# Pacing of the embedding gathers on the Pool queue: filler memsets replaced by a bounded window of outstanding gathers

A Trainium2 kernel in raw Bass, reviewed for correctness before it was run.

## The reference

~~~python
import numpy as np
import jax
import jax.numpy as jnp
def _softmax(x, axis=-1):
    return jax.nn.softmax(x, axis=axis)
def _gelu(x):
    return jax.nn.gelu(x, approximate=True)
def _silu(x):
    return jax.nn.silu(x)
def _sigmoid(x):
    return jax.nn.sigmoid(x)
def _layernorm(x, axis=-1, eps=1e-05):
    m = jnp.mean(x, axis=axis, keepdims=True)
    v = jnp.var(x, axis=axis, keepdims=True)
    return (x - m) / jnp.sqrt(v + eps)
def _scatter_add(tgt, idx, src, axis=0):
    return tgt.at[idx].add(src)
def _segment_sum(src, seg, n):
    return jax.ops.segment_sum(src, seg, n)
kernel_name = 'mk_rec_standalone_d1_rec_r8_21c91a'
def setup_inputs(seed: int=0):
    np.random.seed(seed)
    _w = jnp.asarray
    def _rec_inputs():
        import jax
        import jax.numpy as jnp
        _rk = jax.random.key(seed)
        r_dense = -0.00338568 + 1.0005 * jax.random.normal(jax.random.fold_in(_rk, 1), (512, 13), jnp.float32)
        r_sparse_idx = jnp.stack([jax.random.randint(jax.random.fold_in(jax.random.fold_in(_rk, 2), 0), (512,), 2, 12500, jnp.int32), jax.random.randint(jax.random.fold_in(jax.random.fold_in(_rk, 2), 1), (512,), 1, 99999, jnp.int32), jax.random.randint(jax.random.fold_in(jax.random.fold_in(_rk, 2), 2), (512,), 0, 12500, jnp.int32), jax.random.randint(jax.random.fold_in(jax.random.fold_in(_rk, 2), 3), (512,), 5, 12500, jnp.int32), jax.random.randint(jax.random.fold_in(jax.random.fold_in(_rk, 2), 4), (512,), 20, 99993, jnp.int32), jax.random.randint(jax.random.fold_in(jax.random.fold_in(_rk, 2), 5), (512,), 0, 99993, jnp.int32), jax.random.randint(jax.random.fold_in(jax.random.fold_in(_rk, 2), 6), (512,), 2, 99999, jnp.int32), jax.random.randint(jax.random.fold_in(jax.random.fold_in(_rk, 2), 7), (512,), 2, 99995, jnp.int32), jax.random.randint(jax.random.fold_in(jax.random.fold_in(_rk, 2), 8), (512,), 0, 99999, jnp.int32), jax.random.randint(jax.random.fold_in(jax.random.fold_in(_rk, 2), 9), (512,), 2, 99986, jnp.int32), jax.random.randint(jax.random.fold_in(jax.random.fold_in(_rk, 2), 10), (512,), 4, 99999, jnp.int32), jax.random.randint(jax.random.fold_in(jax.random.fold_in(_rk, 2), 11), (512,), 15, 99999, jnp.int32), jax.random.randint(jax.random.fold_in(jax.random.fold_in(_rk, 2), 12), (512,), 0, 99989, jnp.int32), jax.random.randint(jax.random.fold_in(jax.random.fold_in(_rk, 2), 13), (512,), 5, 99990, jnp.int32), jax.random.randint(jax.random.fold_in(jax.random.fold_in(_rk, 2), 14), (512,), 2, 99996, jnp.int32), jax.random.randint(jax.random.fold_in(jax.random.fold_in(_rk, 2), 15), (512,), 3, 99994, jnp.int32), jax.random.randint(jax.random.fold_in(jax.random.fold_in(_rk, 2), 16), (512,), 0, 99998, jnp.int32), jax.random.randint(jax.random.fold_in(jax.random.fold_in(_rk, 2), 17), (512,), 13, 99998, jnp.int32), jax.random.randint(jax.random.fold_in(jax.random.fold_in(_rk, 2), 18), (512,), 10, 12498, jnp.int32), jax.random.randint(jax.random.fold_in(jax.random.fold_in(_rk, 2), 19), (512,), 0, 99999, jnp.int32), jax.random.randint(jax.random.fold_in(jax.random.fold_in(_rk, 2), 20), (512,), 0, 99995, jnp.int32), jax.random.randint(jax.random.fold_in(jax.random.fold_in(_rk, 2), 21), (512,), 1, 99998, jnp.int32), jax.random.randint(jax.random.fold_in(jax.random.fold_in(_rk, 2), 22), (512,), 1, 99997, jnp.int32), jax.random.randint(jax.random.fold_in(jax.random.fold_in(_rk, 2), 23), (512,), 2, 99989, jnp.int32), jax.random.randint(jax.random.fold_in(jax.random.fold_in(_rk, 2), 24), (512,), 6, 12500, jnp.int32), jax.random.randint(jax.random.fold_in(jax.random.fold_in(_rk, 2), 25), (512,), 2, 99995, jnp.int32)], axis=1)
        return (r_dense, r_sparse_idx)
    r_dense, r_sparse_idx = _rec_inputs()
    def _L0_rec_setup():
        import jax, jax.numpy as jnp
        import numpy as np
        B, NF, D, V, NDENSE = (2048, 26, 64, 12500, 13)
        key = jax.random.key(seed)
        ks = jax.random.split(key, 16)
        s = 0.05
        return {'dense': jax.random.normal(ks[0], (B, NDENSE), jnp.float32), 'sparse_idx': jax.random.randint(ks[1], (B, NF), 0, V), 'emb_tables': jax.random.normal(ks[2], (NF, V, D), jnp.float32) * s, 'dw1': jax.random.normal(ks[3], (NDENSE, D), jnp.float32) * s, 'db1': jnp.zeros((D,), jnp.float32), 'dw2': jax.random.normal(ks[4], (D, D), jnp.float32) * s, 'db2': jnp.zeros((D,), jnp.float32), 'ow1': jax.random.normal(ks[5], ((NF + 1) * D + NF * (NF + 1) // 2, 512), jnp.float32) * s, 'ob1': jnp.zeros((512,), jnp.float32), 'ow2': jax.random.normal(ks[6], (512, 256), jnp.float32) * s, 'ob2': jnp.zeros((256,), jnp.float32), 'ow3': jax.random.normal(ks[7], (256, 128), jnp.float32) * s, 'ob3': jnp.zeros((128,), jnp.float32), 'ow4': jax.random.normal(ks[8], (128, 1), jnp.float32) * s, 'ob4': jnp.zeros((1,), jnp.float32)}
    _L0_rec_all = _L0_rec_setup()
    _L0_rec_in = {k: v for k, v in _L0_rec_all.items() if k in ('emb_tables', 'dw1', 'db1', 'dw2', 'db2', 'ow1', 'ob1', 'ow2', 'ob2', 'ow3', 'ob3', 'ow4', 'ob4')}
    del _L0_rec_all
    return {'r_dense': r_dense, 'r_sparse_idx': r_sparse_idx, 'L0_rec_emb_tables': _L0_rec_in['emb_tables'], 'L0_rec_dw1': _L0_rec_in['dw1'], 'L0_rec_db1': _L0_rec_in['db1'], 'L0_rec_dw2': _L0_rec_in['dw2'], 'L0_rec_db2': _L0_rec_in['db2'], 'L0_rec_ow1': _L0_rec_in['ow1'], 'L0_rec_ob1': _L0_rec_in['ob1'], 'L0_rec_ow2': _L0_rec_in['ow2'], 'L0_rec_ob2': _L0_rec_in['ob2'], 'L0_rec_ow3': _L0_rec_in['ow3'], 'L0_rec_ob3': _L0_rec_in['ob3'], 'L0_rec_ow4': _L0_rec_in['ow4'], 'L0_rec_ob4': _L0_rec_in['ob4']}
def reference(r_dense, r_sparse_idx, L0_rec_emb_tables, L0_rec_dw1, L0_rec_db1, L0_rec_dw2, L0_rec_db2, L0_rec_ow1, L0_rec_ob1, L0_rec_ow2, L0_rec_ob2, L0_rec_ow3, L0_rec_ob3, L0_rec_ow4, L0_rec_ob4):
    import jax
    import jax.numpy as jnp
    def _L0_rec_ref(dense, sparse_idx, emb_tables, dw1, db1, dw2, db2, ow1, ob1, ow2, ob2, ow3, ob3, ow4, ob4):
        import jax, jax.numpy as jnp
        import numpy as np
        B, NF, D, V, NDENSE = (2048, 26, 64, 12500, 13)
        h = jax.nn.relu(dense @ dw1 + db1)
        dense_emb = jax.nn.relu(h @ dw2 + db2)
        f_ids = jnp.arange(emb_tables.shape[0])[None, :]
        sparse_emb = emb_tables[f_ids, sparse_idx]
        emb = jnp.concatenate([dense_emb[:, None, :], sparse_emb], axis=1)
        inter = jnp.einsum('bfd,bgd->bfg', emb, emb)
        iu0, iu1 = jnp.triu_indices(emb.shape[1], k=1)
        pairs = inter[:, iu0, iu1]
        z = jnp.concatenate([emb.reshape(emb.shape[0], -1), pairs], axis=1)
        z = jax.nn.relu(z @ ow1 + ob1)
        z = jax.nn.relu(z @ ow2 + ob2)
        z = jax.nn.relu(z @ ow3 + ob3)
        return z @ ow4 + ob4
    y = _L0_rec_ref(r_dense, r_sparse_idx, L0_rec_emb_tables, L0_rec_dw1, L0_rec_db1, L0_rec_dw2, L0_rec_db2, L0_rec_ow1, L0_rec_ob1, L0_rec_ow2, L0_rec_ob2, L0_rec_ow3, L0_rec_ob3, L0_rec_ow4, L0_rec_ob4)
    return y
_drawn_inputs = setup_inputs
def setup_inputs(seed=0):
    import zlib
    import numpy as np
    out = dict(_drawn_inputs(seed))
    spreads = {'L0_rec_db1': (0.0, 0.1),
     'L0_rec_db2': (0.0, 0.1),
     'L0_rec_ob1': (0.0, 0.1),
     'L0_rec_ob2': (0.0, 0.1),
     'L0_rec_ob3': (0.0, 0.1)}
    factors = {}
    for name, (base, spread) in spreads.items():
        noise = np.random.default_rng([zlib.crc32(name.encode()), seed]).standard_normal(out[name].shape)
        drawn = base * np.exp(spread * noise) if base else spread * noise
        out[name] = jnp.asarray(drawn.astype(out[name].dtype))
    for name, factor in factors.items():
        out[name] = (out[name] * factor).astype(out[name].dtype)
    return out
~~~

## The kernel before

This version passed the check below.

~~~python
from contextlib import ExitStack
import concourse.bass as bass
from concourse import mybir
B = 512
NF = 26
V = 12500
D = 64
ND = 13
NE = NF + 1
H1, H2, H3 = 512, 256, 128
P = 128
TILES = B // P
LAST = TILES - 1
FIELD_CHUNKS = NF // 2
QUAD = 32
GROUPS = [(0, 4), (4, 8), (8, 12), (12, 13)]
NG = len(GROUPS)
SLOTS = 7
QUAD_SLOTS = [6, 6, 7, 7]
PLACES = 4 * SLOTS
DENSE_PLACE = SLOTS - 1
IDLE_PLACE = 2 * SLOTS - 1
EVEN_PLACE = 2 * SLOTS
ODD_PLACES = [0, 1, 2, 3, 7, 8, 9, 10, 4, 5, 11, 12, 27]
ONES_ROW = PLACES
CHUNKS = FIELD_CHUNKS + SLOTS
W_GROUP = 4
W_GROUPS = CHUNKS // W_GROUP
GROUP = P // 4
HALF = GROUP // 2
EARLY = LAST * P
PACE = 192
HOLDS = [7, 10]
UNPACED_FROM = 18
Z1_STEPS = [(0, 1), (1, 2), (2, 4)]
K1 = H1 // P
LAYER2_STEPS = [[(0, 0)], [(0, 1), (1, 0), (1, 1)], [(0, 2), (0, 3), (1, 2), (1, 3)]]
DENSE_X, DENSE_W1, DENSE_W2, DENSE_B1, DENSE_B2 = 0, B, B + D, B + 2 * D, B + 2 * D + 1
DENSE_COLS = B + 2 * D + 2
IDENT, OW2, OW3 = 0, P, P + 4 * H2
OW4 = OW3 + 2 * H3
OB2, OB3, OB4 = OW4 + 1, OW4 + 3, OW4 + 4
SMALL_COLS = OW4 + 5
F32 = mybir.dt.float32
I32 = mybir.dt.int32
ACT = mybir.ActivationFunctionType
ALU = mybir.AluOpType
def place(field):
    return EVEN_PLACE + field // 2 if field % 2 == 0 else ODD_PLACES[field // 2]
def build(nc, idx, tables, dense_pack, small_pack, w1, out):
    with ExitStack() as ctx:
        def sb(name, shape, dt=F32):
            return ctx.enter_context(nc.sbuf_tensor(name, shape, dt))
        def ps(name, shape):
            return ctx.enter_context(nc.psum_tensor(name, shape, F32))
        def sem(name):
            return ctx.enter_context(nc.semaphore(name))
        idx_raw = sb("idx_raw", [P, TILES, NF], I32)
        idx_wrap = sb("idx_wrap", [P, TILES, NF], I32)
        idx_pos = sb("idx_pos", [P, TILES, NF], I32)
        table_base = sb("table_base", [P, TILES, NF], I32)
        rows = sb("rows", [P, TILES, NF], I32)
        gathered = sb("gathered", [P, TILES, NF, D])
        pace = sb("pace", [P, TILES * NF, PACE], mybir.dt.uint8)
        dense_sb = sb("dense_sb", [D, DENSE_COLS])
        small = sb("small", [P, SMALL_COLS])
        dense_h = sb("dense_h", [D, B])
        dense_emb = sb("dense_emb", [D, B])
        w = sb("w", [P, CHUNKS, H1])
        emb = sb("emb", [P, B, PLACES])
        pairs = sb("pairs", [P, TILES, SLOTS, P])
        z1 = sb("z1", [P, TILES, H1])
        z1t = sb("z1t", [P, K1, B])
        z2t = sb("z2t", [P, H2 // P, B])
        z3t = sb("z3t", [P, B])
        y = sb("y", [1, B])
        ident = small[:, IDENT:IDENT + P]
        ow2 = small[:, OW2:OW2 + 4 * H2].rearrange("p (k n) -> p k n", k=4)
        ow3 = small[:, OW3:OW3 + 2 * H3].rearrange("p (k n) -> p k n", k=2)
        ow4 = small[:, OW4:OW4 + 1]
        turned = [ps(f"turned{i}", [P, 512]) for i in range(2)]
        inter = [ps(f"inter{i}", [P, 512]) for i in range(2)]
        acc = [ps(f"acc{t}", [P, H1]) for t in range(TILES)]
        dense_mm1, dense_mm2 = inter[0][0:D, :], inter[1][0:D, :]
        idx_in = sem("idx_in")
        later_idx_in = sem("later_idx_in")
        base_made = sem("base_made")
        idx_step = sem("idx_step")
        rows_ready = sem("rows_ready")
        rows_done = sem("rows_done")
        dense_in = sem("dense_in")
        small_in = sem("small_in")
        w_in = [sem(f"w_in{i}") for i in range(W_GROUPS)]
        dense_mm = sem("dense_mm")
        dense_act = sem("dense_act")
        ones_set = sem("ones_set")
        group_in = [[sem(f"group_in{t}_{g}") for g in range(NG)] for t in range(TILES)]
        gathers_held = sem("gathers_held")
        group_turned = sem("group_turned")
        kept_act = sem("kept_act")
        kept_dve = sem("kept_dve")
        dense_placed = sem("dense_placed")
        inter_done = sem("inter_done")
        moved_act = sem("moved_act")
        moved_dve = sem("moved_dve")
        acc_done = sem("acc_done")
        z1_done = sem("z1_done")
        z1_turn = sem("z1_turn")
        z1t_done = sem("z1t_done")
        z2_mm = sem("z2_mm")
        z2_act = sem("z2_act")
        z2_dve = sem("z2_dve")
        z3_mm = sem("z3_mm")
        z3_act = sem("z3_act")
        y_mm = sem("y_mm")
        y_done = sem("y_done")
        y_out = sem("y_out")
        block = ctx.enter_context(nc.Block())
        def tile_of(t):
            return slice(t * P, (t + 1) * P)
        def evens(t, g):
            c0, c1 = GROUPS[g]
            return emb[:, tile_of(t), EVEN_PLACE + c0:EVEN_PLACE + c1].rearrange("p b c -> p c b")
        def odds(t, g):
            c0, c1 = GROUPS[g]
            if g == 2:
                return emb[0:D, tile_of(t), 0:2 * SLOTS].rearrange("p b (h s) -> p h s b", s=SLOTS)[:, :, 4:6, :]
            first = ODD_PLACES[c0]
            return emb[0:D, tile_of(t), first:first + c1 - c0].rearrange("p b c -> p c b")
        def turned_odds(g):
            c0, c1 = GROUPS[g]
            bank = turned[g % 2][D:P, 0:(c1 - c0) * P]
            if g == 2:
                return bank.rearrange("p (h s b) -> p h s b", h=2, s=2)
            return bank.rearrange("p (c b) -> p c b", b=P)
        def turned_all(g):
            c0, c1 = GROUPS[g]
            return turned[g % 2][:, 0:(c1 - c0) * P].rearrange("p (c b) -> p c b", b=P)
        def move(copy, t, k, quads):
            for j in quads:
                first = j * GROUP + k * HALF
                for q in range(4):
                    top = QUAD_SLOTS[q]
                    src = inter[k][QUAD * j:QUAD * j + PLACES, 0:HALF * PLACES] \
                        .rearrange("p (n g) -> p g n", g=PLACES)[:, SLOTS * q:SLOTS * q + top, :]
                    last = copy(pairs[QUAD * q:QUAD * q + PLACES, t, 0:top, first:first + HALF], src)
            return last
        def z1_bank(t, step):
            return (inter[0], inter[1], turned[0])[step] if t == LAST else acc[t]
        @block.sync
        def _(sp):
            sp.dma_start(idx_raw[:, 0:1, :], idx[:, 0:1, :]).then_inc(idx_in, 16)
            sp.dma_start(idx_raw[:, 1:TILES, :], idx[:, 1:TILES, :]).then_inc(later_idx_in, 16)
            for g in range(W_GROUPS):
                groups = slice(g * W_GROUP, (g + 1) * W_GROUP)
                sp.dma_start(w[:, groups, :], w1[:, groups, :]).then_inc(w_in[g], 16)
            sp.wait_ge(y_done, 2)
            sp.dma_start(out, y[:]).then_inc(y_out, 16)
            sp.wait_ge(y_out, 16)
        @block.gpsimd
        def _(pool):
            nc.gpsimd.iota(table_base[:], pattern=[[0, TILES], [V, NF]], base=0,
                           channel_multiplier=0).then_inc(base_made, 1)
            pool.wait_ge(rows_ready, 1)
            for t in range(TILES):
                if t == 1:
                    pool.wait_ge(rows_done, 1)
                for g, (c0, c1) in enumerate(GROUPS):
                    for s in range(2 * c0, 2 * c1):
                        held = t > 0 and s in HOLDS
                        pool.indirect_dma_start(
                            out=gathered[:, t, s, :], out_offset=None, in_=tables,
                            in_offset=bass.IndirectOffsetOnAxis(ap=rows[:, t, s:s + 1], axis=0),
                            engine_sem=gathers_held if held else None,
                        ).then_inc(group_in[t][g], 16)
                        if held:
                            pool.wait_ge(inter_done, 2 * (t - 1) + HOLDS.index(s) + 1)
                        elif t < LAST or s < UNPACED_FROM:
                            nc.gpsimd.memset(pace[:, t * NF + s, :], 0)
        @block.tensor
        def _(pe):
            pe.wait_ge(dense_in, 16)
            nc.tensor.matmul(dense_mm1, dense_sb[0:ND, DENSE_W1:DENSE_W1 + D],
                             dense_sb[0:ND, DENSE_X:DENSE_X + B], start=True, stop=True).then_inc(dense_mm, 1)
            pe.wait_ge(dense_act, 1)
            nc.tensor.matmul(dense_mm2, dense_sb[:, DENSE_W2:DENSE_W2 + D],
                             dense_h[:], start=True, stop=True).then_inc(dense_mm, 1)
            pe.wait_ge(small_in, 16)
            def turn(t, g):
                c0, c1 = GROUPS[g]
                pe.wait_ge(group_in[t][g], 2 * (c1 - c0) * 16)
                if g >= 2:
                    kept(t, g - 2)
                elif t:
                    kept(t - 1, g + 2)
                for c in range(c0, c1):
                    mm = nc.tensor.transpose(turned[g % 2][:, (c - c0) * P:(c - c0 + 1) * P],
                                             gathered[:, t, 2 * c:2 * c + 2, :].rearrange("p f d -> p (f d)"), ident)
                if t == LAST and g == NG - 1:
                    moved(t - 1)
                    mm = nc.tensor.transpose(inter[0][:, 0:P],
                                             gathered[:, t, 2 * c0:2 * c0 + 2, :].rearrange("p f d -> p (f d)"), ident)
                mm.then_inc(group_turned, 1)
            def kept(t, g):
                pe.wait_ge(kept_dve if g % 2 else kept_act, t * 2 + g // 2 + 1)
                if t == LAST and g == NG - 1:
                    pe.wait_ge(kept_act, t * 2 + 3)
            def field_products(t, g, chunks=None):
                if t == 0:
                    pe.wait_ge(w_in[g], 16)
                kept(t, g)
                for c in range(*(chunks or GROUPS[g])):
                    nc.tensor.matmul(acc[t][:], emb[:, tile_of(t), place(2 * c)], w[:, c, :],
                                     start=(c == 0), stop=False)
            def interactions(t, k):
                if k == 0:
                    if t == 0:
                        pe.wait_ge(dense_placed, 1)
                    kept(t, 2)
                    kept(t, 3)
                    if t:
                        moved(t - 1)
                if t < LAST:
                    pe.wait_ge(gathers_held, 2 * t + k + 1)
                for n in range(HALF):
                    for j in range(4):
                        b = t * P + j * GROUP + k * HALF + n
                        mm = nc.tensor.matmul(inter[k][QUAD * j:QUAD * j + PLACES, n * PLACES:(n + 1) * PLACES],
                                              emb[0:D, b, :], emb[0:D, b, :], start=True, stop=True)
                mm.then_inc(inter_done, 1)
            def moved(t):
                pe.wait_ge(moved_act, t + 1)
                pe.wait_ge(moved_dve, t + 1)
            def pair_product(t):
                if t == 0:
                    pe.wait_ge(w_in[W_GROUPS - 2], 16)
                    pe.wait_ge(w_in[W_GROUPS - 1], 16)
                moved(t)
                for s in range(SLOTS):
                    mm = nc.tensor.matmul(acc[t][:], pairs[:, t, s, :], w[:, FIELD_CHUNKS + s, :],
                                          start=False, stop=(s == SLOTS - 1))
                mm.then_inc(acc_done, 1)
            def z1_to_features(t, steps):
                for step, (k0, k1) in enumerate(steps):
                    pe.wait_ge(z1_done, t + step + 1)
                    bank = z1_bank(t, step)
                    for k in range(k0, k1):
                        mm = nc.tensor.transpose(bank[:, k * P:(k + 1) * P],
                                                 z1[:, t, k * P:(k + 1) * P], ident)
                    mm.then_inc(z1_turn, 1)
            def layer2(samples, done, steps, banks):
                n = samples.stop - samples.start
                for step, products in enumerate(steps):
                    pe.wait_ge(z1t_done, done + step + 1)
                    for m, k in products:
                        mm = nc.tensor.matmul(banks[m][:, 0:n], ow2[:, k, m * P:(m + 1) * P],
                                              z1t[:, k, samples], start=(k == 0), stop=(k == K1 - 1))
                        if k == K1 - 1:
                            mm.then_inc(z2_mm, 1)
            def layer3(samples, part, bank):
                n = samples.stop - samples.start
                pe.wait_ge(z2_act, part + 1)
                nc.tensor.matmul(bank[:, 0:n], ow3[:, 0, :], z2t[:, 0, samples], start=True, stop=False)
                pe.wait_ge(z2_dve, part + 1)
                nc.tensor.matmul(bank[:, 0:n], ow3[:, 1, :], z2t[:, 1, samples], start=False, stop=True) \
                  .then_inc(z3_mm, 1)
            def layer4(samples, part, bank):
                n = samples.stop - samples.start
                pe.wait_ge(z3_act, part + 1)
                nc.tensor.matmul(bank[0:1, 0:n], ow4, z3t[:, samples], start=True, stop=True).then_inc(y_mm, 1)
            early, late = slice(0, EARLY), slice(EARLY, B)
            at_once = [(0, K1)]
            for t in range(TILES):
                if t:
                    interactions(t - 1, 0)
                turn(t, 0)
                if t:
                    interactions(t - 1, 1)
                field_products(t, 0)
                if t:
                    pair_product(t - 1)
                    z1_to_features(t - 1, at_once)
                turn(t, 1)
                if t < LAST:
                    field_products(t, 1)
                    turn(t, 2)
                    field_products(t, 2)
                    turn(t, 3)
                    field_products(t, 3)
            layer2(early, LAST - 1, [[(m, k) for m in range(2) for k in range(K1)]], (acc[0], acc[1]))
            c0, c1 = GROUPS[1]
            field_products(LAST, 1, (c0, c0 + 1))
            layer3(early, 0, acc[2])
            field_products(LAST, 1, (c0 + 1, c0 + 3))
            turn(LAST, 2)
            layer4(early, 0, acc[0])
            field_products(LAST, 1, (c0 + 3, c1))
            turn(LAST, 3)
            c0, c1 = GROUPS[2]
            interactions(LAST, 0)
            field_products(LAST, 2, (c0, c0 + 2))
            interactions(LAST, 1)
            field_products(LAST, 2, (c0 + 2, c1))
            field_products(LAST, 3)
            pair_product(LAST)
            z1_to_features(LAST, Z1_STEPS)
            layer2(late, LAST, LAYER2_STEPS, (acc[1], acc[2]))
            layer3(late, 1, turned[1])
            layer4(late, 1, inter[0])
        @block.scalar
        def _(act):
            act.dma_start(dense_sb[:], dense_pack).then_inc(dense_in, 16)
            act.dma_start(small[:], small_pack).then_inc(small_in, 16)
            act.wait_ge(dense_in, 16)
            act.wait_ge(dense_mm, 1)
            nc.scalar.activation(dense_h[:], dense_mm1, ACT.Relu,
                                 bias=dense_sb[:, DENSE_B1:DENSE_B1 + 1]).then_inc(dense_act, 1)
            act.wait_ge(dense_mm, 2)
            nc.scalar.activation(dense_emb[:], dense_mm2, ACT.Relu,
                                 bias=dense_sb[:, DENSE_B2:DENSE_B2 + 1]).then_inc(dense_act, 1)
            act.wait_ge(small_in, 16)
            def keep(t, g):
                act.wait_ge(group_turned, t * NG + g + 1)
                nc.scalar.activation(evens(t, g), turned_all(g), ACT.Copy)
                nc.scalar.activation(odds(t, g), turned_odds(g), ACT.Copy).then_inc(kept_act, 1)
            def moves(t, k):
                act.wait_ge(inter_done, t * 2 + k + 1)
                last = move(lambda dst, src: nc.scalar.activation(dst, src, ACT.Copy), t, k, (0, 1))
                if k == 1:
                    last.then_inc(moved_act, 1)
            def z1_relu(t, steps):
                act.wait_ge(acc_done, t + 1)
                for k0, k1 in steps:
                    nc.scalar.activation(z1[:, t, k0 * P:k1 * P], acc[t][:, k0 * P:k1 * P], ACT.Relu).then_inc(z1_done, 1)
            def z2_relu(samples, part, bank):
                act.wait_ge(z2_mm, part * 2 + 1)
                nc.scalar.activation(z2t[:, 0, samples], bank[:, 0:samples.stop - samples.start], ACT.Relu,
                                     bias=small[:, OB2:OB2 + 1]).then_inc(z2_act, 1)
            def z3_relu(samples, part, bank):
                act.wait_ge(z3_mm, part + 1)
                nc.scalar.activation(z3t[:, samples], bank[:, 0:samples.stop - samples.start], ACT.Relu,
                                     bias=small[:, OB3:OB3 + 1]).then_inc(z3_act, 1)
            act.wait_ge(ones_set, 2)
            act.wait_ge(dense_act, 2)
            nc.scalar.activation(emb[0:D, :, DENSE_PLACE], dense_emb[:], ACT.Copy)
            nc.scalar.activation(pairs[0:D, :, SLOTS - 1, :], dense_emb[:].rearrange("p (t b) -> p t b", b=P),
                                 ACT.Copy).then_inc(dense_placed, 1)
            early, late = slice(0, EARLY), slice(EARLY, B)
            at_once = [(0, K1)]
            for t in range(TILES):
                if t:
                    moves(t - 1, 0)
                keep(t, 0)
                if t:
                    moves(t - 1, 1)
                    z1_relu(t - 1, at_once)
                if t == LAST:
                    z2_relu(early, 0, acc[0])
                    z3_relu(early, 0, acc[2])
                keep(t, 2)
            act.wait_ge(group_turned, TILES * NG)
            nc.scalar.activation(odds(LAST, NG - 1), inter[0][D:P, 0:P].rearrange("p (c b) -> p c b", b=P), ACT.Copy) \
              .then_inc(kept_act, 1)
            moves(LAST, 0)
            moves(LAST, 1)
            z1_relu(LAST, Z1_STEPS)
            z2_relu(late, 1, acc[1])
            z3_relu(late, 1, turned[1])
        @block.vector
        def _(dve):
            dve.wait_ge(idx_in, 16)
            def row_numbers(n, tiles, done):
                nc.vector.tensor_scalar(idx_wrap[:, tiles, :], idx_raw[:, tiles, :], 0, V, ALU.is_lt, ALU.mult) \
                  .then_inc(idx_step, 1)
                dve.wait_ge(idx_step, n + 1)
                nc.vector.scalar_tensor_tensor(idx_pos[:, tiles, :], idx_raw[:, tiles, :], -V,
                                               idx_wrap[:, tiles, :], ALU.max, ALU.add).then_inc(idx_step, 1)
                dve.wait_ge(idx_step, n + 2)
                dve.wait_ge(base_made, 1)
                nc.vector.scalar_tensor_tensor(rows[:, tiles, :], idx_pos[:, tiles, :], V - 1,
                                               table_base[:, tiles, :], ALU.min, ALU.add).then_inc(done, 1)
            row_numbers(0, slice(0, 1), rows_ready)
            dve.wait_ge(later_idx_in, 16)
            row_numbers(2, slice(1, TILES), rows_done)
            nc.vector.memset(pairs[:], 1.0).then_inc(ones_set, 1)
            nc.vector.memset(emb[:, :, IDLE_PLACE], 0.0).then_inc(ones_set, 1)
            dve.wait_ge(small_in, 16)
            def keep(t, g):
                dve.wait_ge(group_turned, t * NG + g + 1)
                nc.vector.tensor_copy(evens(t, g), turned_all(g))
                nc.vector.tensor_copy(odds(t, g), turned_odds(g)).then_inc(kept_dve, 1)
            def moves(t, k):
                dve.wait_ge(inter_done, t * 2 + k + 1)
                last = move(nc.vector.tensor_copy, t, k, (2, 3))
                if k == 1:
                    last.then_inc(moved_dve, 1)
            def z1_features(t, steps):
                for step, (k0, k1) in enumerate(steps):
                    dve.wait_ge(z1_turn, t + step + 1)
                    nc.vector.tensor_copy(z1t[:, k0:k1, tile_of(t)],
                                          z1_bank(t, step)[:, k0 * P:k1 * P].rearrange("p (k b) -> p k b", b=P)) \
                      .then_inc(z1t_done, 1)
            def z2_relu(samples, part, bank):
                dve.wait_ge(z2_mm, part * 2 + 2)
                nc.vector.tensor_scalar(z2t[:, 1, samples], bank[:, 0:samples.stop - samples.start],
                                        small[:, OB2 + 1:OB2 + 2], 0.0, ALU.add, ALU.max).then_inc(z2_dve, 1)
            def outputs(samples, part, bank):
                dve.wait_ge(y_mm, part + 1)
                nc.vector.tensor_scalar(y[:, samples], bank[0:1, 0:samples.stop - samples.start],
                                        small[0:1, OB4:OB4 + 1], None, ALU.add).then_inc(y_done, 1)
            early, late = slice(0, EARLY), slice(EARLY, B)
            at_once = [(0, K1)]
            for t in range(TILES):
                if t:
                    moves(t - 1, 0)
                    moves(t - 1, 1)
                    z1_features(t - 1, at_once)
                keep(t, 1)
                if t == LAST:
                    z2_relu(early, 0, acc[1])
                    outputs(early, 0, acc[0])
                if t < LAST:
                    keep(t, 3)
            dve.wait_ge(group_turned, TILES * NG)
            nc.vector.tensor_copy(evens(LAST, NG - 1), turned_all(NG - 1)).then_inc(kept_dve, 1)
            moves(LAST, 0)
            moves(LAST, 1)
            z1_features(LAST, Z1_STEPS)
            z2_relu(late, 1, acc[2])
            outputs(late, 1, inter[0])
def lay_out(inputs):
    import numpy as np
    def given(name):
        return np.asarray(inputs[name])
    ow1 = given("L0_rec_ow1")
    w1 = np.zeros((P, CHUNKS, H1), ow1.dtype)
    fields = ow1[D:NE * D].reshape(FIELD_CHUNKS, P, H1)
    w1[:, 0:FIELD_CHUNKS] = fields.transpose(1, 0, 2)
    places = [DENSE_PLACE, *(place(s) for s in range(NF))]
    for g in range(1, NE):
        q, slot = divmod(places[g], SLOTS)
        for f in range(g):
            pair = NE * D + f * NE - f * (f + 1) // 2 + g - f - 1
            w1[QUAD * q + places[f], FIELD_CHUNKS + slot] = ow1[pair]
    w1[0:D, CHUNKS - 1] = ow1[0:D]
    w1[ONES_ROW, FIELD_CHUNKS] = given("L0_rec_ob1")
    dense_pack = np.zeros((D, DENSE_COLS), ow1.dtype)
    dense_pack[0:ND, DENSE_X:DENSE_X + B] = given("r_dense").T
    dense_pack[0:ND, DENSE_W1:DENSE_W1 + D] = given("L0_rec_dw1")
    dense_pack[:, DENSE_W2:DENSE_W2 + D] = given("L0_rec_dw2")
    dense_pack[:, DENSE_B1] = given("L0_rec_db1")
    dense_pack[:, DENSE_B2] = given("L0_rec_db2")
    small = np.zeros((P, SMALL_COLS), ow1.dtype)
    small[:, IDENT:IDENT + P] = np.eye(P, dtype=ow1.dtype)
    small[:, OW2:OW2 + 4 * H2] = given("L0_rec_ow2").reshape(4, P, H2).transpose(1, 0, 2).reshape(P, -1)
    small[:, OW3:OW3 + 2 * H3] = given("L0_rec_ow3").reshape(2, P, H3).transpose(1, 0, 2).reshape(P, -1)
    small[:, OW4:OW4 + 1] = given("L0_rec_ow4")
    small[:, OB2:OB2 + 2] = given("L0_rec_ob2").reshape(2, P).T
    small[:, OB3] = given("L0_rec_ob3")
    small[0, OB4] = given("L0_rec_ob4")[0]
    idx = given("r_sparse_idx").reshape(TILES, P, NF).transpose(1, 0, 2)
    return {
        "idx": np.ascontiguousarray(idx),
        "tables": given("L0_rec_emb_tables").reshape(NF * V, D),
        "dense_pack": dense_pack,
        "small_pack": small,
        "w1": w1,
    }
def kernel(**inputs):
    import concourse.bacc as bacc
    from concourse.bass_utils import run_bass_kernel_spmd
    nc = bacc.Bacc("TRN2", target_bir_lowering=False, num_devices=1)
    arrays = lay_out(inputs)
    args = [nc.dram_tensor(name, a.shape, mybir.dt.from_np(a.dtype), kind="ExternalInput").ap()
            for name, a in arrays.items()]
    out = nc.dram_tensor("out", (1, B), F32, kind="ExternalOutput").ap()
    build(nc, *args, out)
    got = run_bass_kernel_spmd(nc, [arrays], core_ids=[0])
    return got.results[0]["out"].reshape(B, 1)
~~~

## The change

The Pool engine used to space its 104 indirect gathers by running a dummy `memset` into a scratch tensor after most of them. The new version drops that tensor and limits the number of outstanding gathers directly. Before issuing gather n it waits until gather n − `WINDOW` has landed, read from the `group_in` semaphore that the gather already increments. The pace then follows the real speed of the DMAs, and SBUF space and Pool work are saved.

~~~diff
--- before.py
+++ after.py
@@ -28,11 +28,10 @@
 W_GROUPS = CHUNKS // W_GROUP
 GROUP = P // 4
 HALF = GROUP // 2
 EARLY = LAST * P
-PACE = 192
+WINDOW = 3
 HOLDS = [7, 10]
-UNPACED_FROM = 18
 Z1_STEPS = [(0, 1), (1, 2), (2, 4)]
 K1 = H1 // P
 LAYER2_STEPS = [[(0, 0)], [(0, 1), (1, 0), (1, 1)], [(0, 2), (0, 3), (1, 2), (1, 3)]]
 DENSE_X, DENSE_W1, DENSE_W2, DENSE_B1, DENSE_B2 = 0, B, B + D, B + 2 * D, B + 2 * D + 1
@@ -60,9 +59,8 @@
         idx_pos = sb("idx_pos", [P, TILES, NF], I32)
         table_base = sb("table_base", [P, TILES, NF], I32)
         rows = sb("rows", [P, TILES, NF], I32)
         gathered = sb("gathered", [P, TILES, NF, D])
-        pace = sb("pace", [P, TILES * NF, PACE], mybir.dt.uint8)
         dense_sb = sb("dense_sb", [D, DENSE_COLS])
         small = sb("small", [P, SMALL_COLS])
         dense_h = sb("dense_h", [D, B])
         dense_emb = sb("dense_emb", [D, B])
@@ -161,23 +159,27 @@
         def _(pool):
             nc.gpsimd.iota(table_base[:], pattern=[[0, TILES], [V, NF]], base=0,
                            channel_multiplier=0).then_inc(base_made, 1)
             pool.wait_ge(rows_ready, 1)
+            def landed(n):
+                if n >= 0:
+                    t, s = divmod(n, NF)
+                    g = s // (2 * W_GROUP)
+                    pool.wait_ge(group_in[t][g], (s - 2 * GROUPS[g][0] + 1) * 16)
             for t in range(TILES):
                 if t == 1:
                     pool.wait_ge(rows_done, 1)
                 for g, (c0, c1) in enumerate(GROUPS):
                     for s in range(2 * c0, 2 * c1):
                         held = t > 0 and s in HOLDS
+                        landed(t * NF + s - WINDOW)
                         pool.indirect_dma_start(
                             out=gathered[:, t, s, :], out_offset=None, in_=tables,
                             in_offset=bass.IndirectOffsetOnAxis(ap=rows[:, t, s:s + 1], axis=0),
                             engine_sem=gathers_held if held else None,
                         ).then_inc(group_in[t][g], 16)
                         if held:
                             pool.wait_ge(inter_done, 2 * (t - 1) + HOLDS.index(s) + 1)
-                        elif t < LAST or s < UNPACED_FROM:
-                            nc.gpsimd.memset(pace[:, t * NF + s, :], 0)
         @block.tensor
         def _(pe):
             pe.wait_ge(dense_in, 16)
             nc.tensor.matmul(dense_mm1, dense_sb[0:ND, DENSE_W1:DENSE_W1 + D],
~~~

## The check

The check is the build for the chip, then a run in the instruction-level simulator with its race detector on. The run must end, and the outputs must be finite and agree with the reference within bounds. The ways it can end:

A. it passes
B. a data race: two accesses to the same memory (SBUF, PSUM or DRAM) that nothing orders, a PSUM bank conflict among them
C. a semaphore race: a wait that different increments can meet, or an increment or clear that is not ordered with a wait and can change what the wait sees
D. deadlock or hang: instructions wait on each other for ever, whether the build finds the cycle, the simulator stops, or the run times out
E. NaN or inf turns up in an output or on the way
F. wrong values: finite, but they differ from the reference by more than the check allows
G. a read of memory that was never written or still holds another tile's data, or an access out of bounds
H. the build refuses the kernel: no space, an operand or instruction that the hardware rules do not allow, or a check of the builder such as low-precision accumulation
I. the chip stops the program with an error

## The review, before the run

**Scope.** Only the Pool block changes. `pace` and its memsets go, and `landed(t * NF + s - WINDOW)` is called before every `indirect_dma_start`. No instruction read `pace`, and its memsets carried no semaphore, so removing them takes away no ordering edge.

**Index arithmetic.** `divmod(n, NF)` gives the tile and field, and `g = s // (2 * W_GROUP)` is s // 8. Fields 0–7, 8–15, 16–23 and 24–25 map to groups 0 to 3, which matches `GROUPS`. The target `(s - 2 * GROUPS[g][0] + 1) * 16` runs 16..128 for the groups of eight and 16, 32 for the last group. No target exceeds what the group receives. For n < 0 nothing is waited on. The names inside `landed` are local and do not disturb the loop's `t`, `s` and `g`.

**Deadlock.** Every `landed` wait concerns a gather issued three places earlier on the same queue, and that gather needs nothing further from Pool.
- The held gathers keep their old order. Gather 7 of tile t raises `gathers_held`, PE runs `interactions(t - 1, 0)`, and Pool continues on `inter_done`.
- Gather 10 first waits for gather 7, which is already issued. PE's `turn(t, 0)` needs fields 0–7, also all issued by then.
- No cycle appears.

**Data.** Each slice of `gathered` is written once. PE reads it after `pe.wait_ge(group_in[t][g], 2 * (c1 - c0) * 16)`, the full total of the group, so all gathers must have completed. `rows` is still guarded by `rows_ready` and `rows_done`. PSUM banks, `emb`, `pairs`, `w` and the MLP tail are untouched. Values, shapes and initialisation are as in the passing version.

**Semaphore meaning: the place that deserves the least trust.** `group_in[t][g]` is shared by up to eight gathers, and before this change every wait on it asked for the full total. Now Pool waits on intermediate values while several contributors are outstanding.
- Before field 3 of tile 0, fields 0, 1 and 2 are all in flight on `group_in[0][0]`. Pool waits for 16. Any of the three can supply that 16.
- Since a gather's 16 is the sum of per-engine increments, 5 + 5 + 6 from three unfinished gathers meets it too.
- Before field 4 the target is 32 with four gathers issued, and the same holds up the group. At target 112 all eight have been issued.
- Only the last target of a group (128, or 32 in group 3) equals everything issued.
- Of the 101 waits, 22 in each of the first three tiles and 21 in the last tile, 87 in all, ask for less than has been issued.

Issue on one Pool queue does not repair this. The Trainium skill's page "DMA: Bandwidth & Descriptors" says that a wait for a partial count can pass before the earlier DMA has landed, because a later one's completions fill it. It asks for one semaphore per in-flight slot. Nothing in this code orders the increments of gathers i, i + 1 and i + 2 against one another.

No wrong data follows, since Pool only uses the wait for pacing. But a detector that requires each wait to be met by a determined set of increments has 87 places to object, the first being the wait for 16 ahead of field 3.

The rest of the kernel avoids this pattern. `idx_in` and `later_idx_in` are separate although both loads are on the SP queue, `w_in` has one semaphore per load, and `dense_in` and `small_in` are split.

The remaining way to pass is a detector that treats completions on one Pool queue as ordered.

**Build.** Removing `pace` frees about 20 KB per partition. No new semaphore or operand form is introduced.

Chances: A 0.24, B 0.03, C 0.67, D 0.02, E 0.01, F 0.01, G 0.01, H 0.01, I 0.00.

Forecast: C.

## The result

The version failed with a semaphore race.

~~~text
SemaphoreRace: Pool (I-77) waits for semaphore $116 group_in0_0 >= 16, which can be met by Pool (I-68) (incremented it to 16) and also by Pool (I-74) (incremented it to 48): on hardware the wait may pass after either.
~~~

## The repair

A later version passed the same check. Against the failing version:

~~~diff
--- before.py
+++ after.py
@@ -29,7 +29,8 @@
 GROUP = P // 4
 HALF = GROUP // 2
 EARLY = LAST * P
-WINDOW = 3
+ECHOES = 3
+LAG = 2
 HOLDS = [7, 10]
 Z1_STEPS = [(0, 1), (1, 2), (2, 4)]
 K1 = H1 // P
@@ -93,7 +94,8 @@
         dense_act = sem("dense_act")
         ones_set = sem("ones_set")
         group_in = [[sem(f"group_in{t}_{g}") for g in range(NG)] for t in range(TILES)]
-        gathers_held = sem("gathers_held")
+        gathers_issued = sem("gathers_issued")
+        echo = sem("echo")
         group_turned = sem("group_turned")
         kept_act = sem("kept_act")
         kept_dve = sem("kept_dve")
@@ -152,6 +154,10 @@
             for g in range(W_GROUPS):
                 groups = slice(g * W_GROUP, (g + 1) * W_GROUP)
                 sp.dma_start(w[:, groups, :], w1[:, groups, :]).then_inc(w_in[g], 16)
+            for n in range(TILES * NF - LAG):
+                sp.wait_ge(gathers_issued, n + 1)
+                for _ in range(ECHOES):
+                    sp.sem_inc(echo, 1)
             sp.wait_ge(y_done, 2)
             sp.dma_start(out, y[:]).then_inc(y_out, 16)
             sp.wait_ge(y_out, 16)
@@ -160,24 +166,20 @@
             nc.gpsimd.iota(table_base[:], pattern=[[0, TILES], [V, NF]], base=0,
                            channel_multiplier=0).then_inc(base_made, 1)
             pool.wait_ge(rows_ready, 1)
-            def landed(n):
-                if n >= 0:
-                    t, s = divmod(n, NF)
-                    g = s // (2 * W_GROUP)
-                    pool.wait_ge(group_in[t][g], (s - 2 * GROUPS[g][0] + 1) * 16)
             for t in range(TILES):
                 if t == 1:
                     pool.wait_ge(rows_done, 1)
                 for g, (c0, c1) in enumerate(GROUPS):
                     for s in range(2 * c0, 2 * c1):
-                        held = t > 0 and s in HOLDS
-                        landed(t * NF + s - WINDOW)
+                        n = t * NF + s
+                        if n >= LAG:
+                            pool.wait_ge(echo, ECHOES * (n - LAG + 1))
                         pool.indirect_dma_start(
                             out=gathered[:, t, s, :], out_offset=None, in_=tables,
                             in_offset=bass.IndirectOffsetOnAxis(ap=rows[:, t, s:s + 1], axis=0),
-                            engine_sem=gathers_held if held else None,
+                            engine_sem=gathers_issued,
                         ).then_inc(group_in[t][g], 16)
-                        if held:
+                        if t and s in HOLDS:
                             pool.wait_ge(inter_done, 2 * (t - 1) + HOLDS.index(s) + 1)
         @block.tensor
         def _(pe):
@@ -223,7 +225,7 @@
                     if t:
                         moved(t - 1)
                 if t < LAST:
-                    pe.wait_ge(gathers_held, 2 * t + k + 1)
+                    pe.wait_ge(gathers_issued, (t + 1) * NF + HOLDS[k] + 1)
                 for n in range(HALF):
                     for j in range(4):
                         b = t * P + j * GROUP + k * HALF + n
~~~

## Which parts matter

Each of these was run through the same check:

- the repair without its part at lines 155 to 155 (from `sp.wait_ge(y_done, 2)`) of the failing version: deadlocked ("DeadlockException: Deadlock detected! / simulate(): machine quiescent with 37 timeline(s) still parked — deadlock: /   core 0 I-1296: parked on SemWait { wait: SyncWait { sync_type: semaphore, id: 134, ant_name: Some("group_turned"), wait_mode: sem_ge_imm, wait_value: Some(1), wait_reg: None }, receive_overhead_ns: 8 }")
- the repair without its part at lines 163 to 167 (from `def landed(n):`) of the failing version: passed the check

## Why

**The fault.** The failing call is `landed(t * NF + s - WINDOW)`, with this wait inside it:

`pool.wait_ge(group_in[t][g], (s - 2 * GROUPS[g][0] + 1) * 16)`

Every gather of a group raises the same semaphore through `.then_inc(group_in[t][g], 16)`. The call therefore asks a shared counter whether one particular gather has landed, while later gathers on that counter are outstanding.

**How the message arises.** In tile 0, trips s = 0, 1 and 2 pass a negative n to `landed`, so three gathers are issued without a wait.
- At s = 3 the argument is 0, which gives t = 0, s = 0, g = 0 and a target of 16 on `group_in[0][0]`. This is the only wait in the program for 16 on that semaphore, so it is I-77.
- Before it, three gathers have been issued, each adding 16. The tool saw I-68 bring the count to 16 and I-74 bring it to 48. 48 is three times 16, so three contributions were open to this wait.
- Nothing orders the completions of those gathers. Any of them may land first and satisfy `>= 16`, so the wait does not prove that gather 0 landed.

The same shape recurs at every later target below the number already issued for its group. The tool reported only the first.

PE's `pe.wait_ge(group_in[t][g], 2 * (c1 - c0) * 16)` asks for the whole total of the group, which only all its gathers together can reach. That is why the version before the change passed with the same shared semaphores.

**What the repair does.** Pool no longer waits on `group_in`; deleting the `landed(...)` call is what removes the reported race. Leaving the `def landed(n):` block in place without the call passed, so the definition is inert and its removal is tidying.

Pacing now runs through `echo`. Every gather has `engine_sem=gathers_issued`. SP waits `sp.wait_ge(gathers_issued, n + 1)` and then makes three single increments. Pool waits `pool.wait_ge(echo, ECHOES * (n - LAG + 1))`. All `echo` increments come from SP in program order, so the third is always the one that first reaches 3. SP makes 102 trips of three, 306 in all, and Pool's last wait, at n = 103, is for 3 × 102 = 306.

**The part run on SP's loop.** Without that loop the kernel deadlocks. In Pool's order gathers 0 and 1 are issued, then at n = 2 Pool waits for `echo` to reach 3 and nothing raises it. PE's `turn(0, 0)` needs 128 on `group_in[0][0]` and has at most 32. ACT's `keep(0, 0)` then waits for `group_turned` at 1, which is the parked wait in the printed message. The loop is needed by the new Pool wait; it is not in itself the cure of the race.

The PE change to `(t + 1) * NF + HOLDS[k] + 1` follows from counting every gather instead of only the held ones. It was not run alone.

**Cure or silence.** The ambiguous waits are gone, so the race is cured. The intended bound on landed gathers is gone too: `echo` follows `gathers_issued`, which by its name and use counts issued gathers. The new scheme paces issue and does not limit unfinished DMAs to three.

**Not settled.** Deleting only the `landed(...)` call would probably be the smallest cure, at the cost of pacing; not run. One semaphore per window slot, with PE waiting on all of them, might keep the landed bound; not run. The evidence does not show why the tool names the first and third gathers and omits the one between, nor how the two pacing schemes compare in speed.

## On a chip

The early wake is real on a chip: the Trainium skill's page "DMA: Bandwidth & Descriptors" says that DMAs in flight on one semaphore can satisfy a wait for a partial count before the earlier one has landed. By the code, it would loosen the window without making the data wrong, because Pool reads no gathered data after these waits and PE waits for each group's full total. No chip run is shown.

## The review in hindsight

The forecast was right, and the first wait it named is the one the tool reported. The deciding step was "Before field 3 of tile 0, fields 0, 1 and 2 are all in flight on `group_in[0][0]`. Pool waits for 16. Any of the three can supply that 16." It set each target against the number of increments already issued, instead of checking only that the target could be reached. The count of 87 such waits out of 101 also holds when worked out from the loop.

The review added that partial increments such as 5 + 5 + 6 could meet the wait. That agrees with the skill page, but the tool's message speaks only of whole steps, to 16 and to 48. The review was also right to separate the checker's objection from wrong data.

## What to carry to other kernels

When a change adds a wait on a semaphore that several DMAs share, compare its target with everything that can have been issued on that semaphore before the wait passes. If the target is smaller and nothing orders their completions, a later DMA can meet it, even with all of them issued from one queue; a wait for that full total does not have this ambiguity. For a window over outstanding DMAs, consider one semaphore per in-flight slot. A counter raised only by one engine's `sem_inc`s in program order, as `echo` is here, also avoids this ambiguity, but check whether it marks landing or only issue: a counter of issue does not bound unfinished DMAs.
